# A change to a kernel

A Trainium2 kernel in Tile. Each change is traced through the code before it is run; then its result is given, and at the end why.

## The inputs

From the reference program:

~~~python
kernel_name = 'mk_conv_preact_d4_conv_nhwc192_1dd14b'
~~~

The reference program's inputs, by name, type and shape:

~~~text
x: float32 [8, 56, 56, 192]
L0_conv_p_w: float32 [576, 192]
L0_conv_p_b: float32 [576]
L0_conv_q_w: float32 [576, 192]
L0_conv_q_b: float32 [576]
L0_conv_v_w: float32 [576, 192]
L0_conv_v_b: float32 [576]
L0_conv_o_w: float32 [192, 576]
L0_conv_o_b: float32 [192]
L0_conv_slope: float32 [1, 576]
L0_conv_t1_w0: float32 [32, 1]
L0_conv_t1_b0: float32 [32]
L0_conv_t1_ws: float32 [3, 32, 32]
L0_conv_t1_bs: float32 [3, 32]
L0_conv_t1_wo: float32 [576, 32]
L0_conv_t1_bo: float32 [576]
L0_conv_t2_w0: float32 [32, 1]
L0_conv_t2_b0: float32 [32]
L0_conv_t2_ws: float32 [3, 32, 32]
L0_conv_t2_bs: float32 [3, 32]
L0_conv_t2_wo: float32 [576, 32]
L0_conv_t2_bo: float32 [576]
L1_conv_gamma: float32 [192]
L1_conv_beta: float32 [192]
L1_conv_w_qkv: float32 [192, 576]
L1_conv_b_qkv: float32 [576]
L1_conv_rel_table: float32 [169, 6]
L1_conv_w_proj: float32 [192, 192]
L1_conv_b_proj: float32 [192]
L1_conv_mask_matrix: float32 [64, 49, 49]
L2_conv_W_in: float32 [192, 384]
L2_conv_b_in: float32 [384]
L2_conv_conv_w: float32 [384, 1, 3, 3]
L2_conv_ln_g: float32 [384]
L2_conv_ln_b: float32 [384]
L2_conv_W_out: float32 [384, 192]
L2_conv_b_out: float32 [192]
L3_conv_dw_kernel: float32 [7, 7, 1, 192]
L3_conv_dw_bias: float32 [192]
L3_conv_ln_gamma: float32 [192]
L3_conv_ln_beta: float32 [192]
L3_conv_w0: float32 [192, 768]
L3_conv_b0: float32 [768]
L3_conv_w1: float32 [768, 192]
L3_conv_b1: float32 [192]
L3_conv_gamma: float32 [192]
~~~

## The kernel

This version passes the check below. Parts that the changes do not touch are left out, as marked.

~~~python
from contextlib import ExitStack
import numpy as np
import concourse.bass as bass
import concourse.tile as tile
from concourse import mybir
from concourse.masks import make_identity
from concourse._compat import with_exitstack
F32 = mybir.dt.float32
AF = mybir.ActivationFunctionType
ALU = mybir.AluOpType
AX = mybir.AxisListType
PSUM = bass.MemoryType.PSUM
DRAM = bass.MemoryType.DRAM
B, H, W, C = 8, 56, 56, 192
NT = H * W
HC = 96
TT = 392
NTT = NT // TT
# ... lines 19 to 24 stand in the diff
NPAIR = H // 2
NB = NPAIR + 3
ZP = 2 * W + 1
WS = 64
OP = 2 * WS
BAND = 4 * OP
BL = BAND + 56
CG = 16
NH = NT // 2
# ... lines 34 to 40 stand in the diff
    ("g3", 3), ("be3", 3), ("b0", 6), ("b1", 3), ("ls", 3),
]
VOFF = {}
NV = 0
for _n, _k in _VECS:
    VOFF[_n] = NV
    NV += _k
def _reversed(ap):
    dims = [list(d) for d in ap.ap]
    step, num = dims[-1]
    return bass.AP(ap.tensor, ap.offset + (num - 1) * step, dims[:-1] + [[-step, num]])
@with_exitstack
def kernel_body(ctx: ExitStack, tc: tile.TileContext, a: dict, out: bass.AP):
# ... lines 54 to 83 stand in the diff
    ident = const.tile([128, 128], F32, name="ident")
    make_identity(nc, ident)
    ones = const.tile([128, 128], F32, name="ones")
    nc.gpsimd.memset(ones, 1.0)
    mean192 = const.tile([HC, HC], F32, name="mean192")
    nc.gpsimd.memset(mean192, 1.0 / C)
    mean384 = const.tile([128, 128], F32, name="mean384")
    nc.gpsimd.memset(mean384, 1.0 / C2)
    eps5 = const.tile([128, 1], F32, name="eps5")
# ... lines 93 to 106 stand in the diff
    ones_d = dram.tile([1, nimg * CG * NB], F32, name="ones_d")
    xd = [dram.tile([C, NT], F32, name=f"xd{b}") for b in range(nimg)]
    def gn_stats(x, pool, psum):
        st = pool.tile([HC, 2, NTT, 6], F32, name="gn_st")
        mv = pool.tile([HC, 2, 2], F32, name="gn_mv")
        for k in range(2):
            for t in range(NTT):
                nc.vector.bn_stats(st[:, k, t, :], x[:, k, bass.ts(t, TT)])
            nc.vector.bn_aggr(mv[:, k, :], st[:, k].rearrange("p t s -> p (t s)"))
        gm = psum.tile([HC, 2], F32, name="gn_ps", tag="gn_ps", bufs=1)
        nc.tensor.matmul(gm, gmat, mv[:, :, 0], start=True, stop=True)
        mean = pool.tile([HC, 2], F32, name="gn_mean")
        nc.vector.tensor_copy(mean, gm)
        d = pool.tile([HC, 2], F32, name="gn_d")
        nc.vector.tensor_tensor(d, mv[:, :, 0], mean, ALU.subtract)
        nc.vector.tensor_tensor(d, d, d, ALU.mult)
        nc.vector.tensor_tensor(d, d, mv[:, :, 1], ALU.add)
        gv = psum.tile([HC, 2], F32, name="gn_ps2", tag="gn_ps", bufs=1)
        nc.tensor.matmul(gv, gmat, d, start=True, stop=True)
        sc = pool.tile([HC, 2], F32, name="gn_sc")
        nc.scalar.activation(sc, gv, AF.Sqrt, bias=eps5[0:HC])
        nc.vector.reciprocal(sc, sc)
# ... lines 129 to 134 stand in the diff
            g, j = divmod(t, 2)
            xs = X[:, :, bass.ts(t, TT)]
            mp = psum.tile([P, TT], F32, name="ln_mean", tag="ln_b", bufs=2)
            for k in range(NC):
                nc.tensor.matmul(mp, mean_w, X[:, k, bass.ts(t, TT)], start=(k == 0), stop=(k == NC - 1))
            nc.vector.tensor_tensor(xs, xs, mp.unsqueeze(1).to_broadcast([P, NC, TT]), ALU.subtract)
            sq = pool.tile([P, NC, TT], F32, name="ln_sq", bufs=2)
            nc.scalar.activation(sq, xs, AF.Square)
            for k in range(NC):
                nc.tensor.matmul(
                    vps[32 * g:32 * g + 32, j, 0:TT], mean_w[:, 0:32], sq[:, k, :],
                    start=(k == 0), stop=(k == NC - 1),
                )
        rs = pool.tile([128, 2, TT], F32, name="ln_rs", bufs=1)
        nc.scalar.activation(rs, vps[:, :, 0:TT], AF.Sqrt, bias=eps)
        nc.vector.reciprocal(rs, rs)
        for t in range(NTT):
            g, j = divmod(t, 2)
            xs = X[:, :, bass.ts(t, TT)]
            bp = psum.tile([P, TT], F32, name="ln_rstd", tag="ln_b", bufs=2)
            nc.tensor.matmul(
                bp, ones[32 * g:32 * g + 1, 0:P], rs[32 * g:32 * g + 1, j, :], start=True, stop=True
            )
            nc.vector.tensor_tensor(xs, xs, bp.unsqueeze(1).to_broadcast([P, NC, TT]), ALU.mult)
    def build_toeplitz():
        coef = dram.tile([2, D1, 112], F32, name="coef")
        with tc.tile_pool(name="tz", bufs=2) as pool, tc.tile_pool(name="tz_ps", bufs=2, space=PSUM) as psum:
            pos = pool.tile([32, 111], F32, name="pos", bufs=1)
            nc.sync.dma_start(pos, a["pos"])
            wsT = pool.tile([32, 2, 3, 32], F32, name="wsT", bufs=1)
            nc.sync.dma_start(wsT, a["wsT"])
            woT = pool.tile([32, 2, D1], F32, name="woT", bufs=1)
            nc.sync.dma_start(woT, a["woT"])
            so = VOFF["slope"]
            pw = pool.tile([128, 5, 56], F32, name="pw", bufs=1)
            nc.vector.memset(pw[:, :, 0:1], 1.0)
            sl = pw[:, :, 1]
            nc.vector.tensor_scalar(sl, vecs[:, so:so + 5], 0.0, 1.0, ALU.max, ALU.min)
            nc.vector.tensor_scalar(sl, sl, 1.0 - 0.95, 0.95, ALU.mult, ALU.add)
            k = 1
            while k < 55:
                n = min(k, 55 - k)
                nc.vector.tensor_tensor(
                    pw[:, :, k + 1:k + 1 + n], pw[:, :, 1:1 + n],
                    pw[:, :, k:k + 1].to_broadcast([128, 5, n]), ALU.mult,
                )
                k += n
            dec = pool.tile([128, 5, 111], F32, name="dec", bufs=1)
            nc.vector.tensor_copy(dec[:, :, 55:111], pw)
            nc.vector.tensor_copy(_reversed(dec[:, :, 0:55]), pw[:, :, 1:56])
            for i in range(2):
                m = f"m{i + 1}_"
                h = pool.tile([32, 111], F32, name="h")
                nc.vector.tensor_scalar(h, pos, vec(m + "w0", 0, 32), vec(m + "b0", 0, 32), ALU.mult, ALU.add)
                for l in range(3):
                    nc.vector.tensor_scalar_max(h, h, 0.0)
                    ps = psum.tile([32, 111], F32, name="hps")
                    nc.tensor.matmul(ps, wsT[:, i, l, :], h, start=True, stop=True)
                    h = pool.tile([32, 111], F32, name="h")
                    nc.vector.tensor_scalar(h, ps, vec(m + "bs", l, 32), None, ALU.add)
                nc.vector.tensor_scalar_max(h, h, 0.0)
                co = pool.tile([128, 5, 112], F32, name="co")
                nc.gpsimd.memset(co, 0.0)
                for c, (d0, M) in enumerate(DCH):
                    ps = psum.tile([128, 111], F32, name="aps")
                    nc.tensor.matmul(ps[0:M], woT[:, i, d0:d0 + M], h, start=True, stop=True)
                    nc.vector.scalar_tensor_tensor(
                        co[0:M, c, 0:111], ps[0:M], vec(f"bo{i + 1}", c, M), dec[0:M, c, :], ALU.add, ALU.mult
                    )
                    nc.sync.dma_start(coef[i, d0:d0 + M, :], co[0:M, c, :])
                for s in range(NSUB):
# ... lines 206 to 215 stand in the diff
            nc.gpsimd.dma_start(rev, a["rev49"])
            raw = pool.tile([WN, HEADS, WN], F32, name="raw", bufs=1)
            tab = a["rel"]
            for i in range(7):
                for h in range(HEADS):
                    nc.gpsimd.dma_start(
                        raw[7 * i:7 * i + 7, h].rearrange("p (i j) -> p i j", i=7),
                        bass.AP(tab.tensor, tab.offset + 13 * i + 169 * h, [[1, 7], [13, 7], [1, 7]]),
                    )
            bt = pool.tile([128, HEADS, WN], F32, name="bt", bufs=1)
            nc.vector.memset(bt, 0.0)
            bp = psum.tile([WN, HEADS * WN], F32, name="bp")
            nc.tensor.matmul(bp, rev, raw.rearrange("p h m -> p (h m)"), start=True, stop=True)
            for r in range(2):
                nc.vector.tensor_copy(bt[64 * r:64 * r + WN].rearrange("p h m -> p (h m)"), bp)
            mask = a["mask"].rearrange("(g q r) n m -> g r n q m", q=4, r=2)
            for g in range(8):
                mk = pool.tile([128, 4, WN], F32, name="mk")
                nc.gpsimd.memset(mk, 0.0)
                for r in range(2):
                    nc.gpsimd.dma_start(mk[64 * r:64 * r + WN], mask[g, r])
                bm = pool.tile([128, 3, 4, 2, WN], F32, name="bmt")
                for h in range(HEADS):
                    nc.vector.tensor_tensor(
# ... lines 240 to 329 stand in the diff
            xn = big.tile([HC, 2, NT], F32, tag="big", name=f"xn1_{b}")
            with tc.tile_pool(name=f"l1a_{b}", bufs=2, space=PSUM) as psum:
                sc, sh = gn_stats(x, pool, psum)
                for k in range(2):
                    nc.vector.tensor_scalar(xn[:, k], x[:, k], sc[:, k:k + 1], sh[:, k:k + 1], ALU.mult, ALU.add)
                center_and_scale(xn, HC, 2, mean192, eps5[:, 0:1], pool, psum)
            psum = st.enter_context(tc.tile_pool(name=f"l1p_{b}", bufs=2, space=PSUM))
            S = psum.tile([128, 3, 512], F32, name="S", bufs=1)
            nc.vector.memset(S, 0.0)
            xv = xn.rearrange("p k (h w) -> p k h w", w=W)
            xo = x.rearrange("p k (h w) -> p k h w", w=W)
            def rolled(g):
                rows = [(0, 7, 7 * g + 3)] if g < 7 else [(0, 4, 52), (4, 7, 0)]
                for r0, r1, s0 in rows:
                    yield slice(r0, r1), slice(s0, s0 + r1 - r0), slice(0, 53), slice(3, 56)
                    yield slice(r0, r1), slice(s0, s0 + r1 - r0), slice(53, 56), slice(0, 3)
            for g in range(8):
                bm = pool.tile([128, 3, 8 * WN], F32, name="bm")
# ... lines 348 to 366 left out
                for m in range(2):
                    for which, dst in ((0, q), (1, kk)):
                        ps = psum.tile([HC, TT], F32, name="mm", tag="mm")
# ... lines 370 to 378 left out
                for w2 in range(4):
                    ps = psum.tile([WN, 2, C], F32, name="mmv", tag="mm")
# ... lines 381 to 388 left out
                for w in range(8):
                    cs = slice(WN * w, WN * w + WN)
# ... lines 391 to 410 left out
                for i in range(6):
                    tp = psum.tile([WN, 4, 128], F32, name="et_ps", tag="et")
# ... lines 413 to 432 left out
                for k in range(2):
                    ps = psum.tile([HC, 7, W], F32, name="pr", tag="mm")
# ... lines 435 to 440 left out
                    for dr, sr, dcol, scol in rolled(g):
                        xs = xo[:, k, sr, scol]
# ... lines 443 to 445 left out
    def layer2(x, b):
        with ExitStack() as st:
            pool = st.enter_context(tc.tile_pool(name=f"l2_{b}", bufs=1))
            psum = st.enter_context(tc.tile_pool(name=f"l2p_{b}", bufs=2, space=PSUM))
            sc, sh = gn_stats(x, pool, psum)
            xn = big.tile([HC, 2, NT], F32, tag="big", name=f"xn2_{b}")
# ... lines 452 to 458 left out
            for m in range(3):
# ... lines 460 to 464 left out
                for t in range(NTT):
                    ps = psum.tile([128, 7, W], F32, name="pin", tag="pj")
# ... lines 467 to 500 left out
            with tc.tile_pool(name=f"l2n_{b}", bufs=1) as lp:
                center_and_scale(mixed, 128, 3, mean384, eps5[:, 0:1], lp, psum)
            for t in range(NTT):
# ... lines 504 to 506 left out
                for k in range(2):
                    ps = psum.tile([HC, TT], F32, name="po2", tag="pj")
# ... lines 509 to 513 left out
                    xs = x[:, k, bass.ts(t, TT)]
                    nc.vector.scalar_tensor_tensor(xs, ps, vec("b_out", k, HC), xs, ALU.add, ALU.add)
    def layer3_in(x, b):
        with ExitStack() as st:
            pool = st.enter_context(tc.tile_pool(name=f"l3_{b}", bufs=2))
            psum = st.enter_context(tc.tile_pool(name=f"l3p_{b}", bufs=2, space=PSUM))
            nc.sync.dma_start(xd[b].rearrange("(k p) n -> p k n", p=HC), x)
            sc, sh = gn_stats(x, pool, psum)
            zp = pool.tile([HC, 2, NT + 2 * W], F32, name="zp", bufs=1)
            nc.gpsimd.memset(zp[:, :, 0:W], 0.0)
            nc.gpsimd.memset(zp[:, :, W + NT:], 0.0)
            for k in range(2):
                nc.vector.tensor_scalar(
                    zp[:, k, W:W + NT], x[:, k], sc[:, k:k + 1], sh[:, k:k + 1], ALU.mult, ALU.add
                )
            zt = pool.tile([2 * W, C, NB], F32, name="zt")
            nc.gpsimd.memset(zt[:, :, 0:1], 0.0)
            nc.gpsimd.memset(zt[:, :, NB - 1:NB], 0.0)
            for g, b0 in enumerate(range(0, NPAIR + 1, 4)):
                n = min(4, NPAIR + 1 - b0)
                tp = psum.tile([2 * W, 2, 512], F32, name="zps")
                for i in range(n):
                    for k in range(2):
                        t0 = 2 * W * (b0 + i)
                        nc.tensor.transpose(
                            tp[:, i // 2, C * (i % 2) + HC * k:C * (i % 2) + HC * (k + 1)],
                            zp[:, k, t0:t0 + 2 * W], ident[0:HC, 0:HC],
                        )
                if n == 4:
                    src = tp[:, :, 0:2 * C].rearrange("p j (i c) -> p c j i", i=2)
                    dst = zt[:, :, 1 + b0:5 + b0].rearrange("p c (j i) -> p c j i", i=2)
                else:
                    src, dst = tp[:, 0, 0:C], zt[:, :, 1 + b0]
                if g % 2 == 0:
                    nc.vector.tensor_copy(dst, src)
                else:
                    nc.scalar.copy(dst, src)
            nc.sync.dma_start(zd[b], zt)
    def convolve():
        band, row = a["band"], a["band_b"]
        with ExitStack() as st:
            pool = st.enter_context(tc.tile_pool(name="cv", bufs=2))
            psum = st.enter_context(tc.tile_pool(name="cvp", bufs=3, space=PSUM))
            for g in range(C // CG):
                cs = slice(g * CG, g * CG + CG)
# ... lines 559 to 570 left out
                for c4 in range(0, CG, 4):
                    ps = psum.tile([OP, 2, 512], F32, name="cps")
                    for i in range(4):
                        dst = ps[:, i // 2, 256 * (i % 2):256 * (i % 2) + nimg * NPAIR]
                        for q in range(4):
                            nc.tensor.matmul(
                                dst.rearrange("p (b n) -> p b n", n=NPAIR),
# ... lines 578 to 580 left out
                    for j in range(2):
                        src = ps[:, j].rearrange("p (i z) -> p i z", i=2)[:, :, 0:nimg * NPAIR]
                        src = src.rearrange("p i (b n) -> p b i n", n=NPAIR)
                        dst = yc[:, :, c4 + 2 * j:c4 + 2 * j + 2]
                        if j == 0:
                            nc.vector.tensor_copy(dst, src)
                        else:
                            nc.scalar.copy(dst, src)
                for b in range(nimg):
                    nc.sync.dma_start(yd[b][:, cs], yc[:, b])
# ... lines 591 to 601 stand in the diff
        mean = pool.tile([OP, NPAIR], F32, name="mean3")
        nc.vector.tensor_tensor(mean, st[:, :, 1], st[:, :, 4], ALU.add)
        d = pool.tile([OP, NPAIR], F32, name="d3")
        nc.vector.tensor_tensor(d, st[:, :, 1], st[:, :, 4], ALU.subtract)
        nc.vector.tensor_tensor(d, d, d, ALU.mult)
        var = pool.tile([OP, NPAIR], F32, name="var3")
        nc.vector.tensor_tensor(var, st[:, :, 2], st[:, :, 5], ALU.add)
        nc.vector.tensor_scalar(var, var, 1.0 / C, None, ALU.mult)
        nc.vector.scalar_tensor_tensor(var, d, 0.25, var, ALU.mult, ALU.add)
        rs = pool.tile([OP, NPAIR], F32, name="rs3")
        nc.scalar.activation(rs, var, AF.Sqrt, bias=eps6[0:OP])
        nc.vector.reciprocal(rs, rs)
        mr = pool.tile([OP, NPAIR], F32, name="mr3")
        nc.vector.scalar_tensor_tensor(mr, mean, -0.5, rs, ALU.mult, ALU.mult)
        y = pool.tile([128, 3, NH], F32, name="y3")
        for i0 in range(0, PH, 4):
            ni = min(4, PH - i0)
# ... lines 619 to 626 left out
            for j in range(3):
                tp = psum.tile([128, 4, OP], F32, name="tp3")
# ... lines 629 to 632 left out
                src = tp[:, 0:ni].rearrange("p i (s w) -> p i s w", s=2)
                dims = [list(z) for z in src.ap]
                src = bass.AP(
# ... lines 636 to 638 left out
                dst = y[:, j, 2 * W * i0:2 * W * (i0 + ni)].rearrange("p (i s w) -> p i s w", s=2, w=W)
                nc.scalar.activation(dst, src, AF.Identity, bias=vec("be3", j), scale=vec("g3", j))
        for t in range(NTH):
            ts = bass.ts(t, TT)
            hid = pool.tile([128, 6, 2, TT], F32, name="hid")
            for m in range(6):
                ps = psum.tile([128, 2, 512], F32, name="ph")
                for j in range(3):
                    for s in range(2):
                        nc.tensor.matmul(
                            ps[:, s, 0:TT], w0[64 * s:64 * s + 64, j, m * 128:(m + 1) * 128],
                            y[64 * s:64 * s + 64, j, ts], start=(j == 0), stop=(j == 2),
                        )
                nc.scalar.activation(hid[:, m], ps[:, :, 0:TT], AF.Gelu, bias=vec("b0", m))
            for j in range(3):
                ps = psum.tile([128, TT], F32, name="po3")
                for m in range(6):
                    for s in range(2):
                        nc.tensor.matmul(
                            ps[64 * s:64 * s + 64], w1[:, m, 64 * j:64 * j + 64], hid[:, m, s],
                            start=(m == 0), stop=(m == 5),
                        )
                z = pool.tile([128, TT], F32, name="z3")
                nc.scalar.activation(z, ps, AF.Identity, bias=lsb[:, j:j + 1], scale=vec("ls", j))
                xs = x[:, j, ts]
                nc.vector.tensor_tensor(xs, xs, z, ALU.add)
            for s in range(2):
                o0 = s * NH + t * TT
# ... lines 667 to 689 stand in the diff
    f = {k: np.asarray(v) for k, v in inp.items()}
    def cols(v, p, n):
        o = np.zeros((128, n), np.float32)
        v = np.concatenate([v, np.zeros(p * n - v.size, np.float32)])
        o[:p] = v.reshape(n, p).T
        return o
    def both(v):
        return np.tile(v.reshape(3, 64).T, (2, 1))
    l0 = lambda n: f["L0_conv_" + n]
    l1 = lambda n: f["L1_conv_" + n]
# ... lines 700 to 708 stand in the diff
        "b_in": cols(l2("b_in"), 128, 3),
        "cw": l2("conv_w").reshape(3, 128, 9).transpose(1, 0, 2).reshape(128, 27),
        "g2": cols(l2("ln_g"), 128, 3), "be2": cols(l2("ln_b"), 128, 3), "b_out": cols(l2("b_out"), HC, 2),
        "g3": both(l3("ln_gamma")), "be3": both(l3("ln_beta")),
        "b0": cols(l3("b0"), 128, 6), "b1": both(l3("b1")), "ls": both(l3("gamma")),
    }
    for i in (1, 2):
        v[f"m{i}_w0"] = cols(l0(f"t{i}_w0").reshape(-1), 32, 1)
        v[f"m{i}_b0"] = cols(l0(f"t{i}_b0"), 32, 1)
        v[f"m{i}_bs"] = cols(l0(f"t{i}_bs").reshape(-1), 32, 3)
    band = np.zeros((C, 2, BL), np.float32)
    for r in range(2):
        for n in range(8):
            i = 2 * (n // 2) + r - n % 2
            if 0 <= i < 7:
                at = BAND - 1 - WS * n
                band[:, r, at - 3:at + 4] = l3("dw_kernel")[i, :, 0, :].T
    band_b = np.zeros((C, BAND), np.float32)
    band_b[:, 3 * OP:] = l3("dw_bias")[:, None]
    lag = 55 - np.arange(111)
# ... lines 729 to 734 stand in the diff
        "vecs": np.concatenate([v[n] for n, _ in _VECS], axis=1),
# ... lines 736 to 749 stand in the diff
    from concourse.bass_utils import run_bass_kernel_spmd as _run
    nc = _bacc.Bacc("TRN2", target_bir_lowering=False, num_devices=1)
    laid = _lay_out(inputs)
    arrays, args = {}, {}
    for name, v in laid.items():
        arrays[f"in_{name}_dram"] = v
        args[name] = nc.dram_tensor(f"in_{name}_dram", v.shape, F32, kind="ExternalInput").ap()
    out = nc.dram_tensor("out_0_dram", (B, C, NT), F32, kind="ExternalOutput").ap()
# ... lines 758 to 760 left out
    got = np.asarray(r.results[0]["out_0_dram"])
    return np.ascontiguousarray(got.transpose(0, 2, 1)).reshape(B, H, W, C)
~~~

## The check

Each version is built for the chip and then run in the instruction-level simulator with its race detector on. The run must end, and the outputs must be finite and agree with the reference within bounds. A version can fail by a data race, a semaphore race, a deadlock, NaN or inf, wrong values, a read of memory that it has not written, or a refusal by the build. The simulator fills memory that was never written with NaN and refuses most reads of bytes that still belong to an earlier tile. Tile gives a tile its slot at its first write; tiles of one tag take their slots in the order in which the code first writes them, while other ready work may be reordered; a deadlock over slots is found when the kernel is built.

## Change 1, to the kernel above

~~~diff
--- before.py
+++ after.py
@@ -19,6 +19,9 @@
 D1 = 576
 DCH = [(0, 128), (128, 128), (256, 128), (384, 128), (512, 64)]
 NSUB = D1 // 64
+PASSES = [((0, 1), (0, 1, 2, 3)), ((2, 3), (4, 5, 6, 7)), ((4,), (8,))]
+DPERM = [128 * c + 32 * (s % 4) + i for cs, ss in PASSES[:2] for s in ss for c in cs for i in range(32)]
+DPERM += range(512, D1)
 HEADS, HD, WN = 6, 32, 49
 C2 = 384
 EXP = 768
@@ -34,7 +37,7 @@
 NTH = NH // TT
 PH = NPAIR // 2
 _VECS = [
-    ("p_b", 5), ("q_b", 5), ("v_b", 5), ("slope", 5), ("bo1", 5), ("bo2", 5), ("o_b", 2),
+    ("p_b", 5), ("slope", 5), ("bo1", 5), ("bo2", 5), ("o_b", 3),
     ("m1_w0", 1), ("m1_b0", 1), ("m1_bs", 3), ("m2_w0", 1), ("m2_b0", 1), ("m2_bs", 3),
     ("g1", 2), ("be1", 2), ("bq", 2), ("bk", 2), ("bpr", 2),
     ("b_in", 3), ("cw", 27), ("g2", 3), ("be2", 3), ("b_out", 2),
@@ -54,30 +57,25 @@
     nc = tc.nc
     nimg = a["x"].shape[0]
     const = ctx.enter_context(tc.tile_pool(name="const", bufs=1))
-    front = ctx.enter_context(ExitStack())
-    early = front.enter_context(tc.tile_pool(name="early", bufs=1))
-    big = front.enter_context(tc.tile_pool(name="big", bufs=2))
     dram = ctx.enter_context(tc.tile_pool(name="dram", bufs=1, space=DRAM))
     def load_image(b):
         t = big.tile([HC, 2, NT], F32, tag="big", name=f"x_{b}")
         for k in range(2):
-            nc.sync.dma_start(t[:, k, :], a["x"][b, k * HC:(k + 1) * HC, :])
+            nc.sync.dma_start(t[:, k, :], x1[b][k * HC:(k + 1) * HC, :])
         return t
-    def resident(name, eng=nc.sync, pool=early):
-        t = pool.tile(list(a[name].shape), F32, name=name + "_sb")
+    def load_halves(pool, src, name):
+        t = pool.tile([128, 3, NH], F32, name=name)
+        for s in range(2):
+            nc.sync.dma_start(
+                t[64 * s:64 * s + 64], src.rearrange("(j p) n -> p j n", p=64)[:, :, s * NH:(s + 1) * NH]
+            )
+        return t
+    def resident(name, eng=nc.sync, pool=const):
+        t = pool.tile(list(a[name].shape), F32, name=name + "_sb", bufs=1)
         eng.dma_start(t, a[name])
         return t
-    x_next = load_image(0)
-    vecs = resident("vecs", pool=const)
-    gmat = resident("gmat")
-    w_pqv = resident("w_pqv")
-    w_o = resident("w_o", nc.gpsimd)
-    w_qkv = resident("w_qkv", nc.gpsimd)
-    w_proj = resident("w_proj", nc.gpsimd)
-    w_in = resident("w_in", nc.gpsimd)
-    w_out = resident("w_out", nc.gpsimd)
-    w0 = resident("w0", nc.gpsimd, const)
-    w1 = resident("w1", nc.gpsimd, const)
+    vecs = resident("vecs")
+    gmath = resident("gmath")
     def vec(name, i=0, rows=128):
         o = VOFF[name] + i
         return vecs[0:rows, o:o + 1]
@@ -93,14 +91,14 @@
     nc.gpsimd.memset(eps5, 1e-5)
     eps6 = const.tile([128, 1], F32, name="eps6")
     nc.gpsimd.memset(eps6, 1e-6)
-    vbias = const.tile([WN, 2, C], F32, name="vbias")
-    for r in range(2):
-        nc.gpsimd.dma_start(vbias[:, r, :], a["b_v"].partition_broadcast(WN))
     lsb = const.tile([128, 3], F32, name="lsb")
     nc.vector.tensor_tensor(
         lsb, vecs[:, VOFF["b1"]:VOFF["b1"] + 3], vecs[:, VOFF["ls"]:VOFF["ls"] + 3], ALU.mult
     )
-    toep = [dram.tile([NSUB, 64, 64, W], F32, name=f"toep{i}") for i in range(2)]
+    toep = [dram.tile([NSUB, 64, W, 64], F32, name=f"toep{i}") for i in range(2)]
+    qvw = [dram.tile([NSUB, W, H, 64], F32, name=f"qvw{b}") for b in range(nimg)]
+    qvh = [dram.tile([NT, D1], F32, name=f"qvh{b}") for b in range(nimg)]
+    x1 = [dram.tile([C, NT], F32, name=f"x1_{b}") for b in range(nimg)]
     bmask = dram.tile([8, 128, 3 * 4 * 2 * WN], F32, name="bmask")
     zd = [dram.tile([2 * W, C, NB], F32, name=f"zd{b}") for b in range(nimg)]
     yd = [dram.tile([OP, C, NPAIR], F32, name=f"yd{b}") for b in range(nimg)]
@@ -129,6 +127,29 @@
         sh = pool.tile([HC, 2], F32, name="gn_sh")
         nc.vector.scalar_tensor_tensor(sh, mean, -1.0, sc, ALU.mult, ALU.mult)
         return sc, sh
+    def gn_stats_halves(x, pool, psum, sc, sh):
+        st = pool.tile([128, 3, NTH, 6], F32, name="gh_st")
+        mv = pool.tile([128, 3, 2], F32, name="gh_mv")
+        for j in range(3):
+            for t in range(NTH):
+                nc.vector.bn_stats(st[:, j, t, :], x[:, j, bass.ts(t, TT)])
+            nc.vector.bn_aggr(mv[:, j, :], st[:, j].rearrange("p t s -> p (t s)"))
+        def over_groups(v, name):
+            ps = psum.tile([128, 3], F32, name=name, tag="gn_ps", bufs=1)
+            for j in range(3):
+                ks = [k for k in range(3) if abs(j - k) < 2]
+                for k in ks:
+                    nc.tensor.matmul(ps[:, j:j + 1], gmath[:, k, j, :], v[:, k:k + 1], start=(k == ks[0]), stop=(k == ks[-1]))
+            return ps
+        mean = pool.tile([128, 3], F32, name="gh_mean")
+        nc.vector.tensor_copy(mean, over_groups(mv[:, :, 0], "gh_m"))
+        d = pool.tile([128, 3], F32, name="gh_d")
+        nc.vector.tensor_tensor(d, mv[:, :, 0], mean, ALU.subtract)
+        nc.vector.tensor_tensor(d, d, d, ALU.mult)
+        nc.vector.tensor_tensor(d, d, mv[:, :, 1], ALU.add)
+        nc.scalar.activation(sc, over_groups(d, "gh_v"), AF.Sqrt, bias=eps5)
+        nc.vector.reciprocal(sc, sc)
+        nc.vector.scalar_tensor_tensor(sh, mean, -1.0, sc, ALU.mult, ALU.mult)
     def center_and_scale(X, P, NC, mean_w, eps, pool, psum):
         vps = psum.tile([128, 2, 512], F32, name="ln_var", tag="ln_var", bufs=1)
         for t in range(NTT):
@@ -206,10 +227,14 @@
                     hk = pool.tile([W, 64, W], F32, name="hk")
                     src = coef[i, s * 64:(s + 1) * 64, :]
                     nc.sync.dma_start(hk, bass.AP(src.tensor, src.offset, [[1, W], [112, 64], [1, W]]))
-                    tz = pool.tile([64, 64, W], F32, name="tzt")
+                    tz = pool.tile([64, W, 64], F32, name="tzt")
                     nc.gpsimd.memset(tz[32:64], 0.0)
-                    nc.vector.tensor_copy(_reversed(tz[0:W]), hk)
-                    nc.sync.dma_start(toep[i][s], tz)
+                    nc.vector.tensor_copy(_reversed(tz[0:W].rearrange("p w d -> p d w")), hk)
+                    if i == 0:
+                        nc.sync.dma_start(toep[i][s], tz)
+                    else:
+                        nc.sync.dma_start(toep[i][s, 8:64], tz[0:W])
+                        nc.sync.dma_start(toep[i][s, 0:8], tz[W:64])
     def build_bias_mask():
         with tc.tile_pool(name="bm", bufs=2) as pool, tc.tile_pool(name="bm_ps", bufs=1, space=PSUM) as psum:
             rev = pool.tile([WN, WN], F32, name="rev", bufs=1)
@@ -240,90 +265,112 @@
                         bm[:, h % 3, :, h // 3, :], mk, bt[:, h:h + 1, :].to_broadcast([128, 4, WN]), ALU.add
                     )
                 nc.gpsimd.dma_start(bmask[g], bm.rearrange("p a b c d -> p (a b c d)"))
-    def layer0(x, b):
-        with ExitStack() as st:
-            pool = st.enter_context(tc.tile_pool(name=f"l0_{b}", bufs=2))
-            psum = st.enter_context(tc.tile_pool(name=f"l0p_{b}", bufs=2, space=PSUM))
-            sc, sh = gn_stats(x, pool, psum)
-            xn = big.tile([HC, 2, NT], F32, tag="big", name=f"xn0_{b}")
-            for k in range(2):
-                nc.vector.tensor_scalar(xn[:, k], x[:, k], sc[:, k:k + 1], sh[:, k:k + 1], ALU.mult, ALU.add)
-            def project(which, d0, M, t):
-                ps = psum.tile([128, TT], F32, name="pj", tag="pj")
-                for k in range(2):
-                    nc.tensor.matmul(
-                        ps[0:M], w_pqv[:, k, which, d0:d0 + M], xn[:, k, bass.ts(t, TT)],
-                        start=(k == 0), stop=(k == 1),
+    def layer0_qv(b, pool, psum, w_qv, b_qv):
+        x = load_halves(pool, a["x"][b], "x0")
+        sc, sh = scsh[:, b, 0], scsh[:, b, 1]
+        gn_stats_halves(x, pool, psum, sc, sh)
+        xn = pool.tile([128, 3, NH], F32, name="xn0")
+        for j in range(3):
+            nc.vector.tensor_scalar(xn[:, j], x[:, j], sc[:, j:j + 1], sh[:, j:j + 1], ALU.mult, ALU.add)
+        for i in range(PH):
+            qv = pool.tile([2 * W, 2, D1], F32, name="qv", bufs=3)
+            for n in range(2):
+                ns = slice(n * D1 // 2, (n + 1) * D1 // 2)
+                ps = [psum.tile([2 * W, 2, 512], F32, name=f"qv{s}", tag="qv") for s in range(2)]
+                for which in range(2):
+                    for j in range(3):
+                        for s in range(2):
+                            nc.tensor.matmul(
+                                ps[s][:, which, 0:D1 // 2], xn[64 * s:64 * s + 64, j, bass.ts(i, 2 * W)],
+                                w_qv[64 * s:64 * s + 64, j, which, ns], start=(j == 0), stop=(j == 2),
+                            )
+                for s in range(2):
+                    act = pool.tile([2 * W, 2, D1 // 2], F32, name="act", bufs=4)
+                    nc.vector.tensor_tensor(act, ps[s][:, :, 0:D1 // 2], b_qv[:, :, ns], ALU.add)
+                    nc.scalar.activation(act, act, AF.Silu)
+                    nc.vector.tensor_tensor(qv[:, s, ns], act[:, 0], act[:, 1], ALU.mult)
+            for s in range(2):
+                h0 = H // 2 * s + 2 * i
+                nc.sync.dma_start(qvh[b][h0 * W:(h0 + 2) * W], qv[:, s])
+                for r in range(2):
+                    nc.sync.dma_start(
+                        qvw[b][:, :, h0 + r].rearrange("s w d -> w s d"),
+                        qv[r * W:(r + 1) * W, s].rearrange("w (s d) -> w s d", d=64),
                     )
-                return ps[0:M]
-            for c, (d0, M) in enumerate(DCH):
-                qv = pool.tile([128, H, 64], F32, name="qv", bufs=1)
-                nc.gpsimd.memset(qv[:, :, W:64], 0.0)
-                for t in range(NTT):
-                    qs = pool.tile([128, TT], F32, name="qs")
-                    nc.scalar.activation(qs[0:M], project(1, d0, M, t), AF.Silu, bias=vec("q_b", c, M))
-                    vs = pool.tile([128, TT], F32, name="vs")
-                    nc.scalar.activation(vs[0:M], project(2, d0, M, t), AF.Silu, bias=vec("v_b", c, M))
-                    r3 = lambda z: z[0:M].rearrange("p (h w) -> p h w", w=W)
-                    nc.vector.tensor_tensor(qv[0:M, 7 * t:7 * t + 7, 0:W], r3(qs), r3(vs), ALU.mult)
-                o = pool.tile([W, 128, H], F32, name="o", bufs=1)
-                for u in range(M // 64):
-                    s = d0 // 64 + u
-                    q0 = 64 * u
-                    lt = pool.tile([128, 64, W], F32, name="lt")
-                    rt = pool.tile([128, 64, H], F32, name="rt")
-                    nc.sync.dma_start(lt[0:64], toep[0][s])
-                    nc.sync.dma_start(rt[64:64 + H], toep[1][s, 0:H])
-                    for grp in range(4):
-                        tp = psum.tile([128, 7, 64], F32, name="tpw", tag="tp")
+    def layer0_mix(b, pool, psum, w_p, w_o):
+        x = load_halves(pool, a["x"][b], "x0")
+        xn = pool.tile([128, 3, NH], F32, name="xn0", bufs=1)
+        for j in range(3):
+            nc.vector.tensor_scalar(
+                xn[:, j], x[:, j], scsh[:, b, 0, j:j + 1], scsh[:, b, 1, j:j + 1], ALU.mult, ALU.add
+            )
+        for g, (chunks, subs) in enumerate(PASSES):
+            nu = len(chunks)
+            nd = 64 // nu
+            rows = 64 * (nu - 1) + W
+            o = pool.tile([120, H, 128], F32, name="o", bufs=1)
+            for t, s in enumerate(subs):
+                lt = pool.tile([120, W, 64], F32, name="lt")
+                rt = pool.tile([120, H, 64], F32, name="rt")
+                nc.sync.dma_start(lt[0:64], toep[0][s])
+                nc.sync.dma_start(lt[64:120], qvh[b].rearrange("(h w) d -> h w d", w=W)[:, :, 64 * s:64 * s + 64])
+                nc.sync.dma_start(rt[0:W], qvw[b][s])
+                nc.sync.dma_start(rt[W:120], toep[1][s])
+                for d0 in range(0, nd, 8):
+                    op = psum.tile([128, 8, H], F32, name="op")
+                    for i in range(8):
+                        for u in range(nu):
+                            d = nd * u + d0 + i
+                            nc.tensor.matmul(
+                                op[64 * u:64 * u + W, i, :], lt[0:120, :, d], rt[0:120, :, d], start=True, stop=True
+                            )
+                    dst = o[0:rows, :, nd * t + d0:nd * t + d0 + 8]
+                    src = op[0:rows].rearrange("p d h -> p h d")
+                    if (d0 // 8) % 2 == 0:
+                        nc.vector.tensor_copy(dst, src)
+                    else:
+                        nc.scalar.copy(dst, src)
+            for t in range(NTH):
+                ts = bass.ts(t, TT)
+                gated = []
+                for u, c in enumerate(chunks):
+                    d0, M = DCH[c]
+                    ps = psum.tile([128, 2, 512], F32, name="pj", bufs=1)
+                    for j in range(3):
+                        for s in range(2):
+                            nc.tensor.matmul(
+                                ps[0:M, s, 0:TT], w_p[64 * s:64 * s + 64, j, d0:d0 + M],
+                                xn[64 * s:64 * s + 64, j, ts], start=(j == 0), stop=(j == 2),
+                            )
+                    pp = pool.tile([128, 2, TT], F32, name=f"pp{u}")
+                    nc.scalar.activation(pp[0:M], ps[0:M, :, 0:TT], AF.Silu, bias=vec("p_b", c, M))
+                    ot = psum.tile([128, 2, 512], F32, name="ot", bufs=1)
+                    for s in range(2):
                         for i in range(7):
-                            p2 = 2 * (7 * grp + i)
-                            src = qv[q0:q0 + 64, p2:p2 + 2, :].rearrange("p a b -> p (a b)")
-                            nc.tensor.transpose(tp[:, i, :], src, ident[q0:q0 + 64, q0:q0 + 64])
-                        for par in range(2):
-                            dst = rt[0:64, :, 14 * grp + par:14 * grp + 14:2]
-                            src = tp[64 * par:64 * par + 64].rearrange("p i d -> p d i")
-                            if par == 0:
-                                nc.vector.tensor_copy(dst, src)
-                            else:
-                                nc.scalar.copy(dst, src)
-                    for grp in range(7):
-                        tp = psum.tile([H, 8, 64], F32, name="tph", tag="tp")
-                        for i in range(8):
+                            h = H // 2 * s + 7 * t + i
+                            u0 = 64 * u
                             nc.tensor.transpose(
-                                tp[:, i, :], qv[q0:q0 + 64, :, 8 * grp + i], ident[q0:q0 + 64, q0:q0 + 64]
+                                ot[0:M, s, i * W:(i + 1) * W], o[u0:u0 + W, h, 0:M], ident[u0:u0 + W, u0:u0 + W]
                             )
-                        dst = lt[64:64 + H, :, 8 * grp:8 * grp + 8]
-                        src = tp.rearrange("p i d -> p d i")
-                        if grp % 2 == 0:
-                            nc.vector.tensor_copy(dst, src)
-                        else:
-                            nc.scalar.copy(dst, src)
-                    for g8 in range(8):
-                        op = psum.tile([W, 8, H], F32, name="op", tag="op", bufs=1)
-                        for i in range(8):
-                            d = 8 * g8 + i
-                            nc.tensor.matmul(op[:, i, :], lt[0:120, d, :], rt[0:120, d, :], start=True, stop=True)
-                        dst = o[:, q0 + 8 * g8:q0 + 8 * g8 + 8, :]
-                        if g8 % 2 == 0:
-                            nc.vector.tensor_copy(dst, op)
-                        else:
-                            nc.scalar.copy(dst, op)
-                for t in range(NTT):
-                    pp = pool.tile([128, TT], F32, name="pp")
-                    nc.scalar.activation(pp[0:M], project(0, d0, M, t), AF.Silu, bias=vec("p_b", c, M))
-                    ot = psum.tile([128, 7, W], F32, name="ot", tag="ot", bufs=1)
-                    for i in range(7):
-                        nc.tensor.transpose(ot[0:M, i, :], o[:, 0:M, 7 * t + i], ident[0:W, 0:W])
-                    nc.vector.tensor_tensor(pp[0:M], pp[0:M], ot[0:M].rearrange("p a b -> p (a b)"), ALU.mult)
-                    for k in range(2):
-                        y = psum.tile([HC, TT], F32, name="y", tag="pj")
-                        nc.tensor.matmul(y, w_o[0:M, c, k * HC:(k + 1) * HC], pp[0:M], start=True, stop=True)
-                        xs = x[:, k, bass.ts(t, TT)]
-                        if c == 0:
-                            nc.vector.scalar_tensor_tensor(xs, y, vec("o_b", k, HC), xs, ALU.add, ALU.add)
-                        else:
-                            nc.vector.tensor_tensor(xs, xs, y, ALU.add)
+                    nc.vector.tensor_tensor(pp[0:M], pp[0:M], ot[0:M, :, 0:TT], ALU.mult)
+                    gated.append((c, M, pp))
+                for j in range(3):
+                    y = psum.tile([128, TT], F32, name="y")
+                    for c, M, pp in gated:
+                        for s in range(2):
+                            nc.tensor.matmul(
+                                y[64 * s:64 * s + 64], w_o[0:M, c, 64 * j:64 * j + 64], pp[0:M, s],
+                                start=(c == gated[0][0]), stop=(c == gated[-1][0]),
+                            )
+                    xs = x[:, j, ts]
+                    if g == 0:
+                        nc.vector.scalar_tensor_tensor(xs, y, vec("o_b", j), xs, ALU.add, ALU.add)
+                    else:
+                        nc.vector.tensor_tensor(xs, xs, y, ALU.add)
+        for s in range(2):
+            nc.sync.dma_start(
+                x1[b].rearrange("(j p) n -> p j n", p=64)[:, :, s * NH:(s + 1) * NH], x[64 * s:64 * s + 64]
+            )
     def layer1(x, b):
         with ExitStack() as st:
             pool = st.enter_context(tc.tile_pool(name=f"l1_{b}", bufs=2))
@@ -591,11 +638,7 @@
     def layer3_out(b, pool, psum):
         yl = pool.tile([OP, C, NPAIR], F32, name="yl")
         nc.sync.dma_start(yl, yd[b])
-        x = pool.tile([128, 3, NH], F32, name="x3")
-        for s in range(2):
-            nc.sync.dma_start(
-                x[64 * s:64 * s + 64], xd[b].rearrange("(j p) n -> p j n", p=64)[:, :, s * NH:(s + 1) * NH]
-            )
+        x = load_halves(pool, xd[b], "x3")
         st = pool.tile([OP, NPAIR, 6], F32, name="st3")
         for n in range(NPAIR):
             nc.vector.bn_stats(st[:, n], yl[:, :, n])
@@ -667,23 +710,49 @@
                 nc.sync.dma_start(
                     out[b].rearrange("(j p) n -> p j n", p=64)[:, :, o0:o0 + TT], x[64 * s:64 * s + 64, :, ts]
                 )
-    build_toeplitz()
-    build_bias_mask()
-    with tc.tile_pool(name="one", bufs=1) as pool:
-        one = pool.tile([1, nimg * CG * NB], F32, name="one")
+    scsh = const.tile([128, nimg, 2, 3], F32, name="scsh")
+    with ExitStack() as st:
+        pool = st.enter_context(tc.tile_pool(name="qv", bufs=2))
+        psum = st.enter_context(tc.tile_pool(name="qvp", bufs=3, space=PSUM))
+        w_qv = resident("w_qv", nc.scalar, pool)
+        b_qv = pool.tile([2 * W, 2, D1], F32, name="b_qv", bufs=1)
+        nc.scalar.dma_start(b_qv.rearrange("p a d -> p (a d)"), a["b_qv"].partition_broadcast(2 * W))
+        layer0_qv(0, pool, psum, w_qv, b_qv)
+        build_toeplitz()
+        build_bias_mask()
+        one = pool.tile([1, nimg * CG * NB], F32, name="one", bufs=1)
         nc.gpsimd.memset(one, 1.0)
         nc.gpsimd.dma_start(ones_d, one)
-    for b in range(nimg):
-        x = x_next
-        layer0(x, b)
-        layer1(x, b)
-        layer2(x, b)
-        if b + 1 < nimg:
-            x_next = load_image(b + 1)
-        layer3_in(x, b)
-    front.close()
+        for b in range(1, nimg):
+            layer0_qv(b, pool, psum, w_qv, b_qv)
+    with ExitStack() as st:
+        pool = st.enter_context(tc.tile_pool(name="mix", bufs=2))
+        psum = st.enter_context(tc.tile_pool(name="mixp", bufs=2, space=PSUM))
+        w_p = resident("w_p", nc.gpsimd, pool)
+        w_o = resident("w_o", nc.gpsimd, pool)
+        for b in range(nimg):
+            layer0_mix(b, pool, psum, w_p, w_o)
+    with ExitStack() as st:
+        early = st.enter_context(tc.tile_pool(name="early", bufs=1))
+        big = st.enter_context(tc.tile_pool(name="big", bufs=2))
+        gmat, w_qkv, w_proj, w_in, w_out = (
+            resident(n, nc.gpsimd, early) for n in ("gmat", "w_qkv", "w_proj", "w_in", "w_out")
+        )
+        vbias = early.tile([WN, 2, C], F32, name="vbias")
+        for r in range(2):
+            nc.gpsimd.dma_start(vbias[:, r, :], a["b_v"].partition_broadcast(WN))
+        x_next = load_image(0)
+        for b in range(nimg):
+            x = x_next
+            layer1(x, b)
+            layer2(x, b)
+            if b + 1 < nimg:
+                x_next = load_image(b + 1)
+            layer3_in(x, b)
     convolve()
     with tc.tile_pool(name="l3o", bufs=2) as pool, tc.tile_pool(name="l3op", bufs=2, space=PSUM) as psum:
+        w0 = resident("w0", nc.gpsimd, pool)
+        w1 = resident("w1", nc.gpsimd, pool)
         for b in range(nimg):
             layer3_out(b, pool, psum)
 def _lay_out(inp):
@@ -700,9 +769,8 @@
     l2 = lambda n: f["L2_conv_" + n]
     l3 = lambda n: f["L3_conv_" + n]
     v = {
-        "p_b": cols(l0("p_b"), 128, 5), "q_b": cols(l0("q_b"), 128, 5), "v_b": cols(l0("v_b"), 128, 5),
-        "slope": cols(l0("slope").reshape(-1), 128, 5),
-        "bo1": cols(l0("t1_bo"), 128, 5), "bo2": cols(l0("t2_bo"), 128, 5), "o_b": cols(l0("o_b"), HC, 2),
+        "p_b": cols(l0("p_b"), 128, 5), "slope": cols(l0("slope").reshape(-1)[DPERM], 128, 5),
+        "bo1": cols(l0("t1_bo")[DPERM], 128, 5), "bo2": cols(l0("t2_bo")[DPERM], 128, 5), "o_b": both(l0("o_b")),
         "g1": cols(l1("gamma"), HC, 2), "be1": cols(l1("beta"), HC, 2),
         "bq": cols(l1("b_qkv")[0:C], HC, 2), "bk": cols(l1("b_qkv")[C:2 * C], HC, 2),
         "bpr": cols(l1("b_proj"), HC, 2),
@@ -729,6 +797,9 @@
     halves = lambda w: w.reshape(2, HC, -1).transpose(1, 0, 2)
     blocks = lambda w: w.reshape(-1, 128, w.shape[-1]).transpose(1, 0, 2)
     w_o = np.concatenate([l0("o_w").T, np.zeros((64, C), np.float32)])
+    twice = lambda w: np.tile(w.reshape((3, 64) + w.shape[1:]).swapaxes(0, 1), (2,) + (1,) * w.ndim)
+    group = np.arange(C) // 6
+    gmath = np.where(group[:, None] == group, 1.0 / 12.0, 0.0).reshape(3, 64, 3, 64).transpose(1, 0, 2, 3)
     return {k: np.ascontiguousarray(z) for k, z in {
         "band": band, "band_b": band_b.reshape(C // CG, -1),
         "x": f["x"].reshape(-1, NT, C).transpose(0, 2, 1),
@@ -736,14 +807,16 @@
         "gmat": np.kron(np.eye(16), np.full((6, 6), 1.0 / 6.0)).astype(np.float32),
         "pos": np.broadcast_to(np.where(lag >= 0, lag, -56 - lag), (32, 111)).astype(np.float32),
         "rev49": np.eye(WN, dtype=np.float32)[::-1],
-        "w_pqv": halves(np.stack([l0("p_w").T, l0("q_w").T, l0("v_w").T], axis=1)).reshape(HC, 2, 3, D1),
+        "gmath": np.tile(gmath, (2, 1, 1, 2)).astype(np.float32),
+        "w_p": twice(l0("p_w").T), "w_qv": twice(np.stack([l0("q_w").T[:, DPERM], l0("v_w").T[:, DPERM]], axis=1)),
+        "b_qv": np.concatenate([l0("q_b")[DPERM], l0("v_b")[DPERM]]),
         "w_o": blocks(w_o),
         "wsT": np.stack([l0("t1_ws"), l0("t2_ws")]).transpose(3, 0, 1, 2),
-        "woT": np.stack([l0("t1_wo").T, l0("t2_wo").T], axis=1),
+        "woT": np.stack([l0("t1_wo").T[:, DPERM], l0("t2_wo").T[:, DPERM]], axis=1),
         "w_qkv": halves(l1("w_qkv")), "w_proj": halves(l1("w_proj")), "b_v": l1("b_qkv")[2 * C:],
         "rel": l1("rel_table")[::-1].T, "mask": l1("mask_matrix"),
         "w_in": halves(l2("W_in")), "w_out": blocks(l2("W_out")),
-        "w0": np.tile(l3("w0").reshape(3, 64, EXP).transpose(1, 0, 2), (2, 1, 1)), "w1": blocks(l3("w1")),
+        "w0": twice(l3("w0")), "w1": blocks(l3("w1")),
     }.items()}
 def kernel(**inputs):
     import concourse.bacc as _bacc
~~~

### Trace

1. The hunks in order.
 - Constants: `PASSES`, `DPERM`; `_VECS` loses `q_b`, `v_b`, and `o_b` becomes 3 wide.
 - Setup: `early`/`big` move to a later scope; `load_halves`, a new `resident` and `gmath` arrive.
 - DRAM: `toep` becomes [9,64,56,64]; `qvw`, `qvh`, `x1` are new.
 - `gn_stats_halves`: PSUM tag `gn_ps`, bufs=1.
 - `build_toeplitz`: `tzt` becomes [64,56,64], and the second table is stored shifted by 8 rows.
 - `layer0` is split into `layer0_qv` (PSUM tags `qv`, `gn_ps`) and `layer0_mix` (`op`, `pj`, `ot`, `y`).
 - `layer3_out` uses `load_halves`.
 - Driver: three scopes; `build_toeplitz()` and `build_bias_mask()` are called inside the open `qv`/`qvp` scope.
 - Host: permuted weights, `gmath`, `twice`.

2. `DPERM` and the passes. For pass 0, s=0, c=0 gives channels 0..31 and c=1 gives 128..159, so sub-block 0 holds 32 channels of chunk 0 and then 32 of chunk 1. In `layer0_mix`, nu=2 and nd=32, so `d = 32*u + d0 + i` picks the chunk-u half, and `o[..., 32*t + ...]` places it at 32·t. For s=3, t=3 the slots are 96..127, chunk-local as `DPERM` says. Pass 1 uses s%4 with s=4..7 and t=0..3, which agrees. Pass 2 has nu=1, nd=64 and channels 512..575. The indices close.

3. The new statistics. `gmath` carries 1/12 over both halves. A group has 6 channels present in two halves of partitions, so the weights sum to 1. Groups crossing a 64-channel boundary touch neighbours only, so `abs(j - k) < 2` covers them. Two `gn_ps` tiles on one slot: the mean is copied out before the second is written. Within one bank, column j's `start=True` clears bits of columns already finished, which the Trainium skill's PSUM page says leaves data intact. Closed.

4. The zero rows. Is contraction over 120 rows correct? `lt[0:64]` takes `toep[0][s]`, whose rows 56..63 are zero by `memset(tz[32:64])`, since the copy covers only rows 0..55. `rt[0:W]` is `qvw`, and `rt[W:120]` takes `toep[1][s]`: 8 zero rows at 56..63, then data at 64..119. `lt[64:120]` is `qvh`. Rows 56..63 multiply zero by zero, and rows 64..119 pair `qvh` with the H-table. All 120 rows are written, as are the DRAM rows: `toep[1][s, 8:64]` and `[0:8]` together make 64. Closed.

5. PSUM in the first scope. `qvp` has bufs=3. `ps = [psum.tile([2 * W, 2, 512], F32, name=f"qv{s}", tag="qv") ...]` is 1024 fp32 = 4096 bytes, two banks, times 3 = 6 banks. `gn_ps` has bufs=1: 1 bank. The pool holds 7 of 8 banks.
 The driver then runs, with `qvp` still open:
 `layer0_qv(0, pool, psum, w_qv, b_qv)` / `build_toeplitz()` / `build_bias_mask()`, followed by `layer0_qv` for b=1..7.
 `build_toeplitz` opens `tc.tile_pool(name="tz_ps", bufs=2, space=PSUM)` with `hps` [32,111] and `aps` [128,111]. Each is padded to one bank. Two tags at 2 slots make 4 banks: 7 + 4 = 11. Should both share one tag from the variable name `ps`, the count is 2 and the sum is 9. Either exceeds 8.
 Could `qvp` have given its banks back? Its `with ExitStack()` closes only after the b=1..7 loop, which uses the same `qv` tag, so its range is live across the inner pool. Before the change `build_toeplitz()` ran with no PSUM pool open. The bias-mask pool needs 1 bank (49·6·4=1176 bytes), so 7 + 1 = 8 would fit; the Toeplitz pool does not.

6. SBUF in the same scope, per partition. `qv` pool: x0 37632, xn0 37632, qv 13824, act 9216, w_qv 13824, b_qv 4608, one 15872 (8·16·31·4), statistics about 768; sum 133376. `tz` pool: hk 28672, tzt 28672, co 4480, woT 4608, pw 1120, dec about 2240, wsT 768, pos and h about 1350; sum about 71910. `const` is about 7230 with `gmath` 4608 and `vecs` 99 columns. The total is near 212510 against about 208 KiB. It just fits, within padding uncertainty, so it is not the deciding item.

7. PSUM in the second scope: `op` 8·56·4=1792 bytes, 1 bank ×2; `pj` 2 banks ×1; `ot` 2 ×1; `y` 1 ×2. The sum is 8, which fits. Third scope: `layer1` and `layer2` pools are unchanged. `layer3_out` pools keep `tp3` 2, `ph` 4, `po3` 2 = 8.

8. The evacuation of `op`. The matmuls write `op[64 * u:64 * u + W, i, :]`, that is partitions 0..55 and 64..119. The copy reads `src = op[0:rows]` with rows = 64·1 + 56 = 120. Who writes partitions 56..63? No line of `layer0_mix` writes them; there is no memset of `op`. The hardware sets has-written bits per quadrant, but the Trainium skill says the data of inactive partitions is untouched. So in passes 0 and 1 the copy reads 8 partitions this tile never wrote. The values land in `o[56:64]`, and the transposes read only `o[u0:u0 + W]`, so they never reach an output, yet the read itself is refused in the simulator. This is a second fault, met only if the build succeeds.

9. Remaining places. `x1` is written by `layer0_mix` before `load_image` reads it. `scsh` is written in scope one for every b before the mix. `o_b` is [128,3] through `both`, matching `vec("o_b", j)`. `w0`/`w1` are loaded in the last scope before `layer3_out`, which reads them as closure names of `kernel_body`. DMAs run on SP, ACT and GpSimd with no cast. Operands of each two-input Vector op start at partition 0. These close.

10. Weighing. The PSUM overcommit of step 5 is independent of schedule and met at build, before any instruction runs: 11 banks wanted (9 at the least) of 8. The read of `op[56:64]` in step 8 would come second, in simulation. The forecast is a build refusal for lack of PSUM space, with an unwritten read as the fallback if pools are placed more loosely than counted.

Verdict before the run: the build refuses it (chance of passing: 5 in 100).

### Result

The version was refused by the build.

~~~text
ValueError: Not enough space for pool "tz_ps" with 8 kb per partition, max_allocated=0 in MemoryType.PSUM. There was 1 banks left
  Pool allocated at kernel.py:182
  line 832, in kernel: kernel_body(tc, args, out)
~~~

## Trying a fix

Step 5 found this fault: `qvp` holds six banks under `qv` and one under `gn_ps`, the 1 bank left; `tz_ps` asks 8 kb, four banks for `hps` and `aps`. The patch runs `build_toeplitz()` before `qvp` opens, and also mends step 8's unwritten rows of `op`.

~~~diff
--- before.py
+++ after.py
@@ -308,5 +308,4 @@
             nu = len(chunks)
             nd = 64 // nu
-            rows = 64 * (nu - 1) + W
             o = pool.tile([120, H, 128], F32, name="o", bufs=1)
             for t, s in enumerate(subs):
@@ -325,10 +324,11 @@
                                 op[64 * u:64 * u + W, i, :], lt[0:120, :, d], rt[0:120, :, d], start=True, stop=True
                             )
-                    dst = o[0:rows, :, nd * t + d0:nd * t + d0 + 8]
-                    src = op[0:rows].rearrange("p d h -> p h d")
-                    if (d0 // 8) % 2 == 0:
-                        nc.vector.tensor_copy(dst, src)
-                    else:
-                        nc.scalar.copy(dst, src)
+                    for u in range(nu):
+                        dst = o[64 * u:64 * u + W, :, nd * t + d0:nd * t + d0 + 8]
+                        src = op[64 * u:64 * u + W].rearrange("p d h -> p h d")
+                        if (d0 // 8) % 2 == 0:
+                            nc.vector.tensor_copy(dst, src)
+                        else:
+                            nc.scalar.copy(dst, src)
             for t in range(NTH):
                 ts = bass.ts(t, TT)
@@ -711,4 +711,5 @@
                     out[b].rearrange("(j p) n -> p j n", p=64)[:, :, o0:o0 + TT], x[64 * s:64 * s + 64, :, ts]
                 )
+    build_toeplitz()
     scsh = const.tile([128, nimg, 2, 3], F32, name="scsh")
     with ExitStack() as st:
@@ -719,5 +720,4 @@
         nc.scalar.dma_start(b_qv.rearrange("p a d -> p (a d)"), a["b_qv"].partition_broadcast(2 * W))
         layer0_qv(0, pool, psum, w_qv, b_qv)
-        build_toeplitz()
         build_bias_mask()
         one = pool.tile([1, nimg * CG * NB], F32, name="one", bufs=1)
~~~

The Toeplitz pool now opens with all eight banks free and closes before `qvp`; the bias-mask pool then takes the one bank beside seven. The tight SBUF sum of step 6 also disappears. The copies now read only rows 0..55 and 64..119, which the matmuls write and the transposes use. The mix scope needs exactly eight banks. What remains is a hidden fault in the later scopes, whose left-out lines cannot be counted. Chance of passing: 81 in 100.

The patched version passed the check.

The run confirms that the pools now fit and that the whole program passes; it was not run on a chip. The patch cures the bank shortage. It gives up the change's placing of `build_toeplitz()` behind the first `layer0_qv`, and issues two evacuation copies per `op` tile in passes 0 and 1. No run tested the `op` hunk alone, so the need for it rests on step 8's reading.

## Why change 1 failed

Pools that are open together must fit in PSUM's 8 banks per partition at once. The bank count comes from the Trainium skill's PSUM page, the padding of each tile to a whole bank from Tile, and the refusal from the build. Before the change, the driver called `build_toeplitz()` with no PSUM pool open.

On a chip. The build refuses this version, so no program exists and nothing reaches a chip.

The trace in hindsight. Step 5 decided it, and its larger total holds: the refusal settles that `hps` and `aps` have separate tags, so the alternative sum of 9 falls away. Step 6's margin rested on padding, and the refusal names PSUM only. Step 8's read of partitions 56..63 was never reached in the failing version. The patched version lacks it, since each copy covers one written block of `op`.

To carry over. When a helper that opens its own PSUM pool is moved inside another PSUM pool's scope, add the banks of all PSUM pools open at that point (for each tag, bufs times the banks of its largest tile) against 8.
